# A change to a kernel

A Trainium2 kernel in raw Bass. Each change is traced through the code before it is run; then its result is given, and at the end why.

## The inputs

The reference program's inputs, by name, type and shape:

~~~text
x: float32 [64, 128, 256]
adj: float32 [64, 128, 128]
nodemask: float32 [64, 128]
L0_gnn_Wqk: float32 [256, 512]
L0_gnn_Wv: float32 [256, 256]
L1_gnn_W1: float32 [512, 256]
L1_gnn_b1: float32 [512]
L1_gnn_gamma: float32 [512]
L1_gnn_beta: float32 [512]
L1_gnn_W2: float32 [256, 512]
L1_gnn_b2: float32 [256]
~~~

## The kernel

This version passes the check below. Parts that the changes do not touch are left out, as marked.

~~~python
from contextlib import ExitStack
import concourse.bass as bass
from concourse import mybir
ALU = mybir.AluOpType
ACT = mybir.ActivationFunctionType
F32 = mybir.dt.float32
F32R = mybir.dt.float32r
AX_X = mybir.AxisListType.X
P = 128
EPS = 1e-5
class Group:
    def __init__(self, it, k):
        self.n = it * 2 + k
        self.half = it + k // 2
        self.par = k % 2
def wait(eng, sem, value):
    if isinstance(value, int) and value <= 0:
        return
    eng.wait_ge(sem, value)
def plain(eng, sem):
    eng.wait_ge(sem, 1)
def build_program(nc, x, adj, nodemask, Wqk, Wv, W1, b1, gamma, beta, W2, b2, out):
    B, N, D = x.shape
    DH = W1.shape[0]
    GR = 4
    NG = B // GR
    DC = D // P
    HC = DH // P
    GN = GR * N
    W2N = D + 2
    assert N == P and DC == 2 and HC == 4 and GN == 512 and NG % 2 == 0
    with ExitStack() as ctx:
        def sb(name, shape, dt=F32):
            return ctx.enter_context(nc.sbuf_tensor(name, shape, dt))
        def sem(name):
            return ctx.enter_context(nc.semaphore(name))
        ident = sb("ident", [P, P])
        neg_half = sb("neg_half", [P, GR])
        ones_mean = sb("ones_mean", [P, P])
        b2_rows = sb("b2_rows", [P, D])
        cbeta = sb("cbeta", [P, D])
        vec_rows = sb("vec_rows", [3 * HC, P])
        vec_cols = sb("vec_cols", [P, 3 * HC])
        m_hi, m_lo = sb("m_hi", [P, DC, D], F32R), sb("m_lo", [P, DC, D], F32R)
        wv_hi, wv_lo = sb("wv_hi", [P, DC, D], F32R), sb("wv_lo", [P, DC, D], F32R)
        w1_hi, w1_lo = sb("w1_hi", [P, DC, DH], F32R), sb("w1_lo", [P, DC, DH], F32R)
        w2_hi, w2_lo = sb("w2_hi", [P, HC, W2N], F32R), sb("w2_lo", [P, HC, W2N], F32R)
# ... lines 48 to 52 left out
        xt = sb("xt", [P, DC, GN])
        xt_hi, xt_lo = sb("xt_hi", [P, DC, GN], F32R), sb("xt_lo", [P, DC, GN], F32R)
# ... lines 55 to 107 left out
        wqk_raw = sb("wqk_raw", [P, DC, 2 * D])
        wv_raw = sb("wv_raw", [P, DC, D])
        w1_raw = sb("w1_raw", [P, HC, D])
        w2_raw = sb("w2_raw", [P, DC, DH])
        wq_t = h[:, 0, :].rearrange("p (a d) -> p a d", a=DC)
        wk_t = h[:, 1, :].rearrange("p (a d) -> p a d", a=DC)
        w2_t = sq[:, 0:2, :].rearrange("p a (b d) -> p (a b) d", d=D)
        w2_g = sq[:, 2:4, :].rearrange("p a (b d) -> p (a b) d", d=D)
        w2_c = h[:, 2:4, :].rearrange("p a (b d) -> p (a b) d", d=D)
        beta_rows = xt[:, 0, :].rearrange("p (a d) -> p a d", a=HC)
        ps = ctx.enter_context(nc.psum_tensor("ps", [P, 8, 512], F32))
        X_T, A_T, SMALL = (0, 2), 3, 2
        ps_xt = ps[:, 0:2, :]
# ... lines 121 to 124 left out
        W_BANK = (4, 5, 6, 7)
        ps_c2 = ps[:, 6:8, :].rearrange("p a (b d) -> p (a b) d", d=D)
        s = {name: sem(name) for name in """
            w_loaded ident_zero ident_ready consts_ready setup_tr setup_copied m_done m_hi_ready m_lo_ready
            vec_ready w2g_ready cb_done w2c_ready setup_act setup_dve
            xt_done at_done t_done s_done pt_done v_done wt_done pcol_done g_done z_done w1_done w2_done qt_done c2_done
            xt_ready xt_hi_ready xt_lo_ready tt_ready am_ready w_ready wrow_ready wmax_ready wbias_ready e_ready
            einv_ready prow_ready pcol_ready
# ... lines 133 to 138 left out
        loaded = [sem("loaded_even"), sem("loaded_odd")]
        stored = [sem("stored_even"), sem("stored_odd")]
        LOADS = 5
        block = ctx.enter_context(nc.Block())
        @block.sync
        def _(sp):
            def load(g):
                rows = bass.ds(g.n * GR, GR)
                sp.dma_start(x_in[:, g.par], x[rows].rearrange("b n d -> n b d")).then_inc(loaded[g.par], 16)
                sp.dma_start(a_in[:, g.par], adj[rows].rearrange("b n e -> n b e")).then_inc(loaded[g.par], 16)
                sp.dma_start(edge_in[:, g.par], adj[rows, 0, :].partition_broadcast(P)).then_inc(loaded[g.par], 16)
                sp.dma_start(mask_in[:, g.par], nodemask[rows].partition_broadcast(P)).then_inc(loaded[g.par], 16)
                sp.dma_start(mrow_in[:, g.par], nodemask[rows]).then_inc(loaded[g.par], 16)
            def load_over(old, new):
                wait(sp, s["mv1_ready"], old.n + 1)
                wait(sp, s["he_ready"], old.n + 1)
                load(new)
            def store(g):
                plain(sp, s["w_loaded"])
                sp.wait_ge(s["y_ready"], g.n * GR + GR)
                sp.dma_start(out[bass.ds(g.n * GR, GR)].rearrange("b n d -> n b d"), y[:, g.par]).then_inc(
                    stored[g.par], 16)
            load(Group(0, 0))
            sp.dma_start(wqk_raw[:], Wqk.rearrange("(c p) a -> p c a", p=P)).then_inc(s["w_loaded"], 16)
            sp.dma_start(wv_raw[:], Wv.rearrange("(c p) a -> p c a", p=P)).then_inc(s["w_loaded"], 16)
            sp.dma_start(w1_raw[:], W1.rearrange("(c p) a -> p c a", p=P)).then_inc(s["w_loaded"], 16)
            sp.dma_start(w2_raw[:], W2.rearrange("(c p) a -> p c a", p=P)).then_inc(s["w_loaded"], 16)
            for i, v in enumerate((b1, gamma, beta)):
                sp.dma_start(vec_rows[i * HC:(i + 1) * HC], v.rearrange("(c p) -> c p", p=P)).then_inc(
                    s["w_loaded"], 16)
            sp.dma_start(b2_rows[:], b2.partition_broadcast(P)).then_inc(s["w_loaded"], 16)
            load(Group(0, 1))
            for k in range(2):
                load_over(Group(0, k), Group(0, k + 2))
            with sp.Fori(1, NG // 2 - 1) as it:
                for k in range(2):
                    store(Group(it - 1, k))
                    load_over(Group(it, k), Group(it, k + 2))
            for k in range(NG - 4, NG):
                store(Group(0, k))
            for par in range(2):
                sp.wait_ge(stored[par], 16 * (NG // 2))
        @block.tensor
        def _(pe):
            def split_product(o, w, m, first, last):
                for j, (a, b) in enumerate(((1, 0), (0, 1), (0, 0))):
                    mm = nc.tensor.matmul(o, w[a], m[b], start=first and j == 0, stop=last and j == 2)
                return mm
            def setup():
                pe.wait_ge(s["w_loaded"], 16 * 8)
                pe.wait_ge(s["ident_ready"], 1)
                nc.tensor.transpose(ps[:, 7, 0:3 * HC], vec_rows[:], ident[0:3 * HC, 0:3 * HC]).then_inc(
                    s["setup_tr"], 1)
                for part in range(2):
                    for a in range(DC):
                        for c in range(DC):
                            mm = nc.tensor.transpose(ps[:, part, a * D + c * P:a * D + (c + 1) * P],
                                                     wqk_raw[:, c, part * D + a * P:part * D + (a + 1) * P], ident[:])
                    mm.then_inc(s["setup_tr"], 1)
                for c in range(DC):
                    for hc in range(HC):
                        mm = nc.tensor.transpose(ps[:, 3 + c, hc * P:(hc + 1) * P],
                                                 w1_raw[:, hc, c * P:(c + 1) * P], ident[:])
                mm.then_inc(s["setup_tr"], 1)
                for hc in range(HC):
                    for c in range(DC):
                        off = (hc % 2) * D + c * P
                        mm = nc.tensor.transpose(ps[:, 5 + hc // 2, off:off + P],
                                                 w2_raw[:, c, hc * P:(hc + 1) * P], ident[:])
                mm.then_inc(s["setup_tr"], 1)
                pe.wait_ge(s["setup_copied"], 2)
                for c in range(DC):
                    for a in range(DC):
                        mm = nc.tensor.matmul(ps[:, 2, c * D:(c + 1) * D], wq_t[:, a, c * P:(c + 1) * P],
                                              wk_t[:, a, :], start=a == 0, stop=a == DC - 1)
                mm.then_inc(s["m_done"], 1)
                pe.wait_ge(s["w2g_ready"], 2)
                pe.wait_ge(s["consts_ready"], 1)
                for hc in range(HC):
                    nc.tensor.matmul(ps[:, 7, 0:D], ones_mean[:], w2_g[:, hc, :], start=hc == 0, stop=hc == HC - 1)
                for hc in range(HC):
                    mm = nc.tensor.matmul(ps[:, 7, D:2 * D], beta_rows[:, hc, :], w2_t[:, hc, :],
                                          start=hc == 0, stop=hc == HC - 1)
                mm.then_inc(s["cb_done"], 1)
            def transpose_inputs(m):
                pe.wait_ge(loaded[m.par], 16 * LOADS * (m.half + 1))
                wait(pe, s["r1_ready"], m.n * GR)
                for c in range(DC):
                    for k in range(GR):
                        mm = nc.tensor.transpose(ps_xt[:, c, k * N:(k + 1) * N],
                                                 x_in[:, m.par, k, c * P:(c + 1) * P], ident[:])
                mm.then_inc(s["xt_done"], 1)
            def transpose_adj(m):
                wait(pe, s["ssq_ready"], m.n - 1)
                for k in range(GR):
                    mm = nc.tensor.transpose(ps_at[:, k, :], a_in[:, m.par, k, :], ident[:])
                mm.then_inc(s["at_done"], 1)
            def t_product(n):
                pe.wait_ge(s["xt_lo_ready"], n.n + 1)
                for co in range(DC):
                    for c in range(DC):
                        mm = split_product(ps_xt[:, co, :],
                                           (m_hi[:, c, co * P:(co + 1) * P], m_lo[:, c, co * P:(co + 1) * P]),
                                           (xt_hi[:, c, :], xt_lo[:, c, :]), c == 0, c == DC - 1)
                mm.then_inc(s["t_done"], 1)
            def s_product(n):
                pe.wait_ge(s["tt_ready"], n.n + 1)
                pe.wait_ge(s["xt_ready"], n.n + 1)
                for k in range(GR):
                    for c in range(DC):
                        mm = nc.tensor.matmul(ps_s[:, k, :], tt[:, c, k * N:(k + 1) * N], xt[:, c, k * N:(k + 1) * N],
                                              start=c == 0, stop=c == DC - 1)
                mm.then_inc(s["s_done"], 1)
            def p_transposes(n):
                pe.wait_ge(s["pn_ready"], n.n + 1)
                pe.wait_ge(s["ht_ready"], n.n + 1)
                for k in range(GR):
                    mm = nc.tensor.transpose(ps_at[:, k, :], pn[:, k, :], ident[:])
                mm.then_inc(s["pt_done"], 1)
            def v_product(n, ks):
                for k in ks:
                    for c in range(DC):
                        mm = split_product(ps_v[:, k, :], (xt_hi[:, c, k * N:(k + 1) * N],
                                                           xt_lo[:, c, k * N:(k + 1) * N]),
                                           (wv_hi[:, c, :], wv_lo[:, c, :]), c == 0, c == DC - 1)
                    mm.then_inc(s["v_done"], 1)
            def w_transpose(n):
                pe.wait_ge(s["w_ready"], n.n * GR + GR)
                nc.tensor.transpose(ps[0:GR, 2, 0:N], w_col[:], ident[:]).then_inc(s["wt_done"], 1)
            def p_transpose(n):
                plain(pe, s["ident_ready"])
                pe.wait_ge(s["prow_ready"], n.n + 1)
                nc.tensor.transpose(ps[:, 2, N:N + GR], p_row[:], ident[0:GR, 0:GR]).then_inc(s["pcol_done"], 1)
            def g_product(n):
                pe.wait_ge(s["rr_ready"], n.n + 1)
                pe.wait_ge(s["pcol_ready"], n.n + 1)
                for k in range(GR):
                    mm = nc.tensor.matmul(ps_s[:, k, :], ht[:, k, :], rr[:, k, :], start=True, stop=True)
                mm.then_inc(s["g_done"], 1)
# ... lines 278 to 308 left out
            def q_transposes(g):
                pe.wait_ge(s["q_ready"], g.n + 1)
                for k in range(GR):
                    mm = nc.tensor.transpose(ps_at[:, k, :], q[:, k * N:(k + 1) * N], ident[:])
                mm.then_inc(s["qt_done"], 1)
            def c2_product(g):
                for k in range(GR):
                    pe.wait_ge(s["u_ready"], g.n * GR + k + 1)
                    mm = nc.tensor.matmul(ps_c2[:, k, :], gp[:, g.par, k, :], u[:, k, :], start=True, stop=True)
                mm.then_inc(s["c2_done"], 1)
            def step(g, n, m, last):
                if g:
                    z_product(g)
                if n:
                    t_product(n)
                if last:
                    c2_product(last)
                if g:
                    w1_product(g)
                if n:
                    s_product(n)
                    p_transposes(n)
                    v_product(n, (0, 1))
                    w_transpose(n)
                    v_product(n, (2, 3))
                if g:
                    w2_product(g, 0)
                if n:
                    p_transpose(n)
                if g:
                    w2_product(g, 1)
                    w2_product(g, 2)
                    if n:
                        pe.wait_ge(s["rr_ready"], n.n + 1)
                    else:
                        pe.wait_ge(s["ssq_ready"], g.n)
                    q_transposes(g)
                    w2_product(g, 3)
                if m:
                    transpose_inputs(m)
                if n:
                    g_product(n)
                if m:
                    transpose_adj(m)
            setup()
            pe.wait_ge(s["setup_act"], 1)
            pe.wait_ge(s["setup_dve"], 1)
            transpose_inputs(Group(0, 0))
            transpose_adj(Group(0, 0))
            step(None, Group(0, 0), Group(0, 1), None)
            step(Group(0, 0), Group(0, 1), Group(0, 2), None)
            step(Group(0, 1), Group(0, 2), Group(0, 3), Group(0, 0))
            with pe.Fori(1, NG // 2 - 1) as it:
# ... lines 362 to 365 left out
            c2_product(Group(0, NG - 1))
        @block.scalar
        def _(act):
            def setup():
                act.wait_ge(s["setup_tr"], 2)
                nc.scalar.copy(wq_t, ps[:, 0, :].rearrange("p (a d) -> p a d", a=DC)).then_inc(s["setup_copied"], 1)
                act.wait_ge(s["w_loaded"], 16 * 8)
                nc.scalar.copy(wv_hi[:], wv_raw[:]).then_inc(s["m_hi_ready"], 1)
                act.wait_ge(s["setup_tr"], 4)
                nc.scalar.copy(w1_hi[:], ps[:, 3:5, :]).then_inc(s["m_hi_ready"], 1)
                act.wait_ge(s["m_done"], 1)
                nc.scalar.copy(m_hi[:], ps[:, 2, :].rearrange("p (a d) -> p a d", a=DC)).then_inc(s["m_hi_ready"], 1)
                act.wait_ge(s["cb_done"], 1)
                act.wait_ge(s["w2c_ready"], 1)
                nc.scalar.copy(cbeta[:], ps[:, 7, D:2 * D]).then_inc(s["m_hi_ready"], 1)
                nc.scalar.copy(w2_hi[:, :, 0:D], w2_c).then_inc(s["setup_act"], 1)
            def zt_high(g):
                act.wait_ge(s["z_done"], g.n + 1)
                nc.scalar.copy(zt_hi[:], ps_zt).then_inc(s["zt_hi_ready"], 1)
            def t_copy(n):
                act.wait_ge(s["t_done"], n.n + 1)
                nc.scalar.copy(tt[:], ps_xt).then_inc(s["tt_ready"], 1)
            def hidden(g):
                for hc in range(HC):
                    act.wait_ge(s["w1_done"], g.n * HC + hc + 1)
                    if hc == 0:
                        wait(act, s["h_lo_ready"], g.n * HC)
                    nc.scalar.activation(h[:, hc, :], ps[:, W_BANK[hc], :], ACT.Relu,
                                         bias=vec_cols[:, hc:hc + 1]).then_inc(s["h_ready"], 1)
                    act.wait_ge(s["h_ready"], g.n * HC + hc + 1)
                    nc.scalar.copy(h_hi[:, hc, :], h[:, hc, :]).then_inc(s["h_hi_ready"], 1)
                wait(act, s["q1_ready"], g.n)
                nc.scalar.activation(sq[:], h[:], ACT.Square).then_inc(s["sq_ready"], 1)
            def final_norm(g):
                act.wait_ge(s["nmr_ready"], g.n + 1)
                wait(act, stored[g.par], 16 * g.half)
                for k in range(GR):
                    nc.scalar.activation(y[:, g.par, k, :], f[:, k, :], ACT.Identity, bias=nmr[:, k:k + 1],
                                         scale=rstd2[:, k:k + 1]).then_inc(s["y_ready"], 1)
            def softmax_exp(n):
                act.wait_ge(s["wbias_ready"], n.n + 1)
                nc.scalar.activation(e_row[:], w_row[:], ACT.Exp, bias=w_bias[:], scale=1.0 / 16.0,
                                     accum_out=e_sum[:]).then_inc(s["e_ready"], 1)
            def u_copy(g):
                for k in range(GR):
                    act.wait_ge(s["w2_done"], g.n * GR + k + 1)
                    if k == 0:
                        wait(act, s["u_ready"], g.n * GR)
                    nc.scalar.copy(u0[:, k, :], ps[:, W_BANK[k], 0:W2N]).then_inc(s["u0_ready"], 1)
            def g_copy(n):
                act.wait_ge(s["g_done"], n.n + 1)
                wait(act, s["c2_done"], n.n - 1)
                nc.scalar.copy(gp[:, n.par], ps_s).then_inc(s["gp_ready"], 1)
            def xt_copy(m):
                act.wait_ge(s["xt_done"], m.n + 1)
                nc.scalar.copy(xt[:], ps_xt).then_inc(s["xt_ready"], 1)
            def xt_high(m):
                act.wait_ge(s["xt_ready"], m.n + 1)
                nc.scalar.copy(xt_hi[:], xt[:]).then_inc(s["xt_hi_ready"], 1)
            def step(g, n, m, last):
                if g:
                    zt_high(g)
                if n:
                    t_copy(n)
                if g:
                    hidden(g)
                if n:
                    softmax_exp(n)
                if last:
                    final_norm(last)
                if g:
                    u_copy(g)
                if m:
                    xt_copy(m)
                if n:
                    g_copy(n)
                if m:
                    xt_high(m)
            setup()
            xt_copy(Group(0, 0))
            xt_high(Group(0, 0))
            step(None, Group(0, 0), Group(0, 1), None)
            step(Group(0, 0), Group(0, 1), Group(0, 2), None)
            step(Group(0, 1), Group(0, 2), Group(0, 3), Group(0, 0))
            with act.Fori(1, NG // 2 - 1) as it:
# ... lines 451 to 455 left out
        @block.vector
        def _(dve):
            V = nc.vector
            def setup():
                dve.wait_ge(s["setup_tr"], 1)
                V.tensor_copy(vec_cols[:], ps[:, 7, 0:3 * HC]).then_inc(s["vec_ready"], 1)
                dve.wait_ge(s["setup_tr"], 3)
                V.tensor_copy(wk_t, ps[:, 1, :].rearrange("p (a d) -> p a d", a=DC)).then_inc(s["setup_copied"], 1)
                dve.wait_ge(s["setup_tr"], 5)
                dve.wait_ge(s["vec_ready"], 1)
                dve.wait_ge(s["consts_ready"], 1)
                V.tensor_copy(w2_t, ps[:, 5:7, :].rearrange("p a (b d) -> p (a b) d", d=D)).then_inc(s["w2g_ready"], 1)
                for hc in range(HC):
                    V.tensor_scalar(beta_rows[:, hc, :], ones_mean[:], vec_cols[:, 2 * HC + hc:2 * HC + hc + 1],
                                    float(DH), ALU.mult, ALU.mult)
                for hc in range(HC):
                    off = (hc % 2) * D
                    ins = V.tensor_scalar(w2_g[:, hc, :], ps[:, 5 + hc // 2, off:off + D],
                                          vec_cols[:, HC + hc:HC + hc + 1], None, ALU.mult)
                ins.then_inc(s["w2g_ready"], 1)
                dve.wait_ge(s["m_hi_ready"], 2)
                V.tensor_tensor(wv_lo[:], wv_raw[:], wv_hi[:].bitcast(F32), ALU.subtract)
                V.tensor_tensor(w1_lo[:], ps[:, 3:5, :], w1_hi[:].bitcast(F32), ALU.subtract)
                dve.wait_ge(s["m_hi_ready"], 3)
                V.tensor_tensor(m_lo[:], ps[:, 2, :].rearrange("p (a d) -> p a d", a=DC), m_hi[:].bitcast(F32),
                                ALU.subtract)
                dve.wait_ge(s["cb_done"], 1)
                dve.wait_ge(s["w2g_ready"], 2)
                V.tensor_tensor(w2_c, w2_g, ps[:, 7, 0:D].unsqueeze(1).to_broadcast([P, HC, D]),
                                ALU.subtract).then_inc(s["w2c_ready"], 1)
                dve.wait_ge(s["setup_act"], 1)
                dve.wait_ge(s["w2c_ready"], 1)
                V.tensor_tensor(w2_lo[:, :, 0:D], w2_c, w2_hi[:, :, 0:D].bitcast(F32),
                                ALU.subtract).then_inc(s["setup_dve"], 1)
            def xt_low(m):
                dve.wait_ge(s["xt_hi_ready"], m.n + 1)
                V.tensor_tensor(xt_lo[:], xt[:], xt_hi[:].bitcast(F32), ALU.subtract).then_inc(s["xt_lo_ready"], 1)
            def final_stats(g):
                dve.wait_ge(s["c2_done"], g.n + 1)
                dve.wait_ge(s["base_ready"], g.n + 1)
# ... lines 496 to 498 left out
                for k in range(GR):
                    ins = V.bn_stats(st2[:, k, :], f[:, k, :])
                ins.then_inc(s["st2_ready"], 1)
                plain(dve, s["vec_ready"])
                dve.wait_ge(s["st2_ready"], g.n + 1)
                for k in range(GR):
                    ins = V.bn_aggr(mv2[:, k, :], st2[:, k, :])
                ins.then_inc(s["mv2_ready"], 1)
                dve.wait_ge(s["mv2_ready"], g.n + 1)
                V.tensor_scalar(ve2[:], mv2[:, :, 1], EPS, None, ALU.add).then_inc(s["ve2_ready"], 1)
            def final_bias(g):
                dve.wait_ge(s["rstd2_ready"], g.n + 1)
                V.scalar_tensor_tensor(out=nmr[:], in0=mv2[:, :, 0], scalar=-1.0, in1=rstd2[:], op0=ALU.mult,
                                       op1=ALU.mult).then_inc(s["nmr_ready"], 1)
            def zt_low(g):
                dve.wait_ge(s["zt_hi_ready"], g.n + 1)
                V.tensor_tensor(zt_lo[:], ps_zt, zt_hi[:].bitcast(F32), ALU.subtract).then_inc(s["zt_lo_ready"], 1)
            def incidence(n):
                dve.wait_ge(loaded[n.par], 16 * LOADS * (n.half + 1))
                wait(dve, s["pn_ready"], n.n)
                V.tensor_scalar(hn[:], a_in[:, n.par], 0.0, None, ALU.not_equal).then_inc(s["hn_ready"], 1)
                dve.wait_ge(s["at_done"], n.n + 1)
                wait(dve, s["g_done"], n.n)
                V.tensor_scalar(ht[:], ps_at, 0.0, None, ALU.not_equal).then_inc(s["ht_ready"], 1)
                dve.wait_ge(s["ht_ready"], n.n + 1)
                V.tensor_reduce(cnt[:], ht[:], AX_X, ALU.add).then_inc(s["cnt_ready"], 1)
                dve.wait_ge(s["cnt_ready"], n.n + 1)
                V.tensor_scalar(cnt1[:], cnt[:], 1.0, None, ALU.max).then_inc(s["cnt1_ready"], 1)
                dve.wait_ge(s["cnt1_ready"], n.n + 1)
                V.reciprocal(be[:], cnt1[:]).then_inc(s["be_ready"], 1)
# ... lines 529 to 543 left out
            def dots(n):
                dve.wait_ge(s["am_ready"], n.n + 1)
                dve.wait_ge(s["s_done"], n.n + 1)
                for k in range(GR):
                    V.tensor_tensor_reduce(dot_junk[:, k, :], ps_s[:, k, :], am[:, k, :], 1.0, 0.0, ALU.mult, ALU.add,
                                           w_col[:, k:k + 1]).then_inc(s["w_ready"], 1)
            def r_scale(n):
                dve.wait_ge(s["pt_done"], n.n + 1)
                dve.wait_ge(s["be_ready"], n.n + 1)
                V.tensor_tensor(rr[:], ps_at, be[:].unsqueeze(2).to_broadcast([P, GR, N]),
                                ALU.mult).then_inc(s["rr_ready"], 1)
            def softmax_max(n):
                dve.wait_ge(s["wt_done"], n.n + 1)
                V.tensor_tensor(w_row[:], ps[0:GR, 2, 0:N], mrow_in[:, n.par], ALU.mult).then_inc(s["wrow_ready"], 1)
                dve.wait_ge(s["wrow_ready"], n.n + 1)
                V.tensor_reduce(w_max[:], w_row[:], AX_X, ALU.max).then_inc(s["wmax_ready"], 1)
                dve.wait_ge(s["wmax_ready"], n.n + 1)
                V.tensor_scalar(w_bias[:], w_max[:], -1.0 / 16.0, None, ALU.mult).then_inc(s["wbias_ready"], 1)
            def softmax_scale(n):
                dve.wait_ge(s["e_ready"], n.n + 1)
                V.reciprocal(e_inv[:], e_sum[:]).then_inc(s["einv_ready"], 1)
                dve.wait_ge(s["einv_ready"], n.n + 1)
                V.tensor_scalar(p_row[:], e_row[:], e_inv[:], None, ALU.mult).then_inc(s["prow_ready"], 1)
# ... lines 567 to 575 left out
            def x1_stats(n):
                for k in range(GR):
                    dve.wait_ge(s["r1_ready"], n.n * GR + k + 1)
                    V.bn_stats(st1[:, k, :], r1[:, k, :]).then_inc(s["st1_ready"], 1)
# ... lines 580 to 587 left out
            def x1_apply(n):
                dve.wait_ge(s["rstd1_ready"], n.n + 1)
                wait(dve, s["base_ready"], n.n - 1)
                for k in range(GR):
                    V.tensor_scalar(x1[:, n.par, k, :], r1[:, k, :], mv1[:, k, 0:1], rstd1[:, k:k + 1],
                                    ALU.subtract, ALU.mult).then_inc(s["x1_ready"], 1)
# ... lines 594 to 605 left out
            def u_rows(g):
                dve.wait_ge(s["rs_ready"], g.n + 1)
                wait(dve, s["c2_done"], g.n)
                for k in range(GR):
                    V.scalar_tensor_tensor(out=u[:, k, :], in0=u0[:, k, 0:D], scalar=rs[:, k:k + 1], in1=cbeta[:],
                                           op0=ALU.mult, op1=ALU.add).then_inc(s["u_ready"], 1)
            def step(g, n, m, last):
                if g:
                    zt_low(g)
                if n:
                    incidence(n)
                if last:
                    final_stats(last)
                if g:
                    hidden_low(g, 0)
                if n:
                    degrees(n)
                if g:
                    for hc in range(1, HC):
                        hidden_low(g, hc)
                if last:
                    final_bias(last)
                if n:
                    dots(n)
                    r_scale(n)
                    softmax_max(n)
                    softmax_scale(n)
                    residual(n)
                    x1_stats(n)
                    x1_aggregate(n)
                if g:
                    square_sums(g)
                if n:
                    x1_apply(n)
                if g:
                    hidden_stats(g)
                if m:
                    xt_low(m)
                if g:
                    u_rows(g)
            setup()
            xt_low(Group(0, 0))
            step(None, Group(0, 0), Group(0, 1), None)
            step(Group(0, 0), Group(0, 1), Group(0, 2), None)
            step(Group(0, 1), Group(0, 2), Group(0, 3), Group(0, 0))
            with dve.Fori(1, NG // 2 - 1) as it:
# ... lines 652 to 658 left out
        def _(pool):
            Q = nc.gpsimd
            def setup():
                Q.memset(ident[:], 0.0).then_inc(s["ident_zero"], 1)
                pool.wait_ge(s["ident_zero"], 1)
                Q.affine_select(out=ident[:], in_=ident[:], compare_op=ALU.not_equal, fill=1.0, base=0,
                                pattern=[[-1, P]], channel_multiplier=1).then_inc(s["ident_ready"], 1)
                Q.memset(neg_half[:], -0.5)
                Q.memset(w2_hi[:, :, D:W2N].bitcast(F32), 1.0 / DH)
                Q.memset(w2_lo[:, :, D:W2N].bitcast(F32), 0.0)
                Q.memset(ones_mean[:], 1.0 / DH).then_inc(s["consts_ready"], 1)
                pool.wait_ge(s["consts_ready"], 1)
            def masked_adj(n):
                pool.wait_ge(loaded[n.par], 16 * LOADS * (n.half + 1))
                wait(pool, s["w_ready"], n.n * GR)
                Q.tensor_tensor(am[:], a_in[:, n.par], mask_in[:, n.par], ALU.mult).then_inc(s["am_ready"], 1)
            def base_rows(g):
                pool.wait_ge(s["x1_ready"], g.n * GR + GR)
                Q.tensor_tensor(base0[:], x1[:, g.par], b2_rows[:].unsqueeze(1).to_broadcast([P, GR, D]),
                                ALU.add).then_inc(s["base0_ready"], 1)
                pool.wait_ge(s["base0_ready"], g.n + 1)
                wait(pool, s["f_ready"], g.n)
                Q.tensor_tensor(base[:], base0[:], x1[:, g.par], ALU.add).then_inc(s["base_ready"], 1)
            def final_rstd(g):
                pool.wait_ge(s["ve2_ready"], g.n + 1)
                wait(pool, s["y_ready"], g.n * GR)
                Q.tensor_tensor(rstd2[:], ve2[:], neg_half[:], ALU.pow).then_inc(s["rstd2_ready"], 1)
            def edge_weights(n):
                pool.wait_ge(s["hn_ready"], n.n + 1)
                wait(pool, s["deg_ready"], n.n)
                Q.tensor_tensor(he[:], hn[:], edge_in[:, n.par], ALU.mult).then_inc(s["he_ready"], 1)
            def scaled_incidence(n):
                pool.wait_ge(s["dn_ready"], n.n + 1)
                wait(pool, s["pt_done"], n.n)
                Q.tensor_tensor(pn[:], hn[:], dn[:].unsqueeze(2).to_broadcast([P, GR, N]),
                                ALU.mult).then_inc(s["pn_ready"], 1)
            def square_blocks(g):
                pool.wait_ge(s["sq_ready"], g.n + 1)
                Q.tensor_tensor(q1[:], sq[:, 0:2, :], sq[:, 2:4, :], ALU.add).then_inc(s["q1_ready"], 1)
                pool.wait_ge(s["q1_ready"], g.n + 1)
                wait(pool, s["qt_done"], g.n)
                Q.tensor_tensor(q[:], q1[:, 0, :], q1[:, 1, :], ALU.add).then_inc(s["q_ready"], 1)
            def hidden_rstd(g):
                pool.wait_ge(s["hve_ready"], g.n + 1)
                wait(pool, s["u_ready"], g.n * GR)
                Q.tensor_tensor(rs[:], hve[:], neg_half[:], ALU.pow).then_inc(s["rs_ready"], 1)
            def x1_rstd(n):
                pool.wait_ge(s["ve1_ready"], n.n + 1)
                Q.tensor_tensor(rstd1[:], ve1[:], neg_half[:], ALU.pow).then_inc(s["rstd1_ready"], 1)
            def step(g, n, last):
                if n:
                    masked_adj(n)
                    edge_weights(n)
                    scaled_incidence(n)
                if last:
                    final_rstd(last)
                if g:
                    base_rows(g)
                    square_blocks(g)
                if n:
                    x1_rstd(n)
                if g:
                    hidden_rstd(g)
            setup()
            pool.wait_ge(s["w_loaded"], 16 * 8)
            step(None, Group(0, 0), None)
            step(Group(0, 0), Group(0, 1), None)
            step(Group(0, 1), Group(0, 2), Group(0, 0))
            with pool.Fori(1, NG // 2 - 1) as it:
                for k in range(2):
# ... lines 729 to 732 left out
_INS = ['x', 'adj', 'nodemask', 'L0_gnn_Wqk', 'L0_gnn_Wv', 'L1_gnn_W1', 'L1_gnn_b1', 'L1_gnn_gamma', 'L1_gnn_beta',
        'L1_gnn_W2', 'L1_gnn_b2']
def kernel(**inputs):
# ... lines 736 to 741 left out
    for name in _INS:
        a = _np.ascontiguousarray(inputs[name])
        arrays[f"in_{name}"] = a
        args.append(nc.dram_tensor(f"in_{name}", a.shape, _mybir.dt.from_np(a.dtype), kind="ExternalInput").ap())
    shape = inputs['x'].shape
    args.append(nc.dram_tensor("out_x", shape, _mybir.dt.float32, kind="ExternalOutput").ap())
# ... lines 748 to 751 left out
~~~

## The check

Each version is built for the chip and then run in the instruction-level simulator with its race detector on. The run must end, and the outputs must be finite and agree with the reference within bounds. A version can fail by a data race, a semaphore race, a deadlock, NaN or inf, wrong values, a read of memory that it has not written, or a refusal by the build. The simulator fills memory that was never written with NaN and refuses most reads of bytes that still belong to an earlier tile.

## Change 1, to the kernel above

~~~diff
--- before.py
+++ after.py
@@ -114,7 +114,7 @@
         w2_t = sq[:, 0:2, :].rearrange("p a (b d) -> p (a b) d", d=D)
         w2_g = sq[:, 2:4, :].rearrange("p a (b d) -> p (a b) d", d=D)
         w2_c = h[:, 2:4, :].rearrange("p a (b d) -> p (a b) d", d=D)
-        beta_rows = xt[:, 0, :].rearrange("p (a d) -> p a d", a=HC)
+        beta_rows = f[:, 0:2, :].rearrange("p a (b d) -> p (a b) d", d=P)
         ps = ctx.enter_context(nc.psum_tensor("ps", [P, 8, 512], F32))
         X_T, A_T, SMALL = (0, 2), 3, 2
         ps_xt = ps[:, 0:2, :]
@@ -125,8 +125,9 @@
         W_BANK = (4, 5, 6, 7)
         ps_c2 = ps[:, 6:8, :].rearrange("p a (b d) -> p (a b) d", d=D)
         s = {name: sem(name) for name in """
-            w_loaded ident_zero ident_ready consts_ready setup_tr setup_copied m_done m_hi_ready m_lo_ready
-            vec_ready w2g_ready cb_done w2c_ready setup_act setup_dve
+            wqk_loaded wv_loaded w12_loaded ident_zero ident_ready consts_ready setup_tr setup_copied m_done
+            m_hi_ready m_lo_ready wv_hi_ready wv_lo_ready w1_hi_ready w1_lo_ready w2_hi_ready w2_lo_ready
+            vec_ready w2t_ready w2g_ready cb_done w2c_ready cbeta_ready
             xt_done at_done t_done s_done pt_done v_done wt_done pcol_done g_done z_done w1_done w2_done qt_done c2_done
             xt_ready xt_hi_ready xt_lo_ready tt_ready am_ready w_ready wrow_ready wmax_ready wbias_ready e_ready
             einv_ready prow_ready pcol_ready
@@ -154,19 +155,11 @@
                 wait(sp, s["he_ready"], old.n + 1)
                 load(new)
             def store(g):
-                plain(sp, s["w_loaded"])
+                plain(sp, loaded[0])
                 sp.wait_ge(s["y_ready"], g.n * GR + GR)
                 sp.dma_start(out[bass.ds(g.n * GR, GR)].rearrange("b n d -> n b d"), y[:, g.par]).then_inc(
                     stored[g.par], 16)
             load(Group(0, 0))
-            sp.dma_start(wqk_raw[:], Wqk.rearrange("(c p) a -> p c a", p=P)).then_inc(s["w_loaded"], 16)
-            sp.dma_start(wv_raw[:], Wv.rearrange("(c p) a -> p c a", p=P)).then_inc(s["w_loaded"], 16)
-            sp.dma_start(w1_raw[:], W1.rearrange("(c p) a -> p c a", p=P)).then_inc(s["w_loaded"], 16)
-            sp.dma_start(w2_raw[:], W2.rearrange("(c p) a -> p c a", p=P)).then_inc(s["w_loaded"], 16)
-            for i, v in enumerate((b1, gamma, beta)):
-                sp.dma_start(vec_rows[i * HC:(i + 1) * HC], v.rearrange("(c p) -> c p", p=P)).then_inc(
-                    s["w_loaded"], 16)
-            sp.dma_start(b2_rows[:], b2.partition_broadcast(P)).then_inc(s["w_loaded"], 16)
             load(Group(0, 1))
             for k in range(2):
                 load_over(Group(0, k), Group(0, k + 2))
@@ -184,40 +177,48 @@
                 for j, (a, b) in enumerate(((1, 0), (0, 1), (0, 0))):
                     mm = nc.tensor.matmul(o, w[a], m[b], start=first and j == 0, stop=last and j == 2)
                 return mm
-            def setup():
-                pe.wait_ge(s["w_loaded"], 16 * 8)
+            def wqk_transposes():
                 pe.wait_ge(s["ident_ready"], 1)
-                nc.tensor.transpose(ps[:, 7, 0:3 * HC], vec_rows[:], ident[0:3 * HC, 0:3 * HC]).then_inc(
-                    s["setup_tr"], 1)
+                pe.wait_ge(s["wqk_loaded"], 16)
                 for part in range(2):
                     for a in range(DC):
                         for c in range(DC):
-                            mm = nc.tensor.transpose(ps[:, part, a * D + c * P:a * D + (c + 1) * P],
+                            mm = nc.tensor.transpose(ps[:, 4 + part, a * D + c * P:a * D + (c + 1) * P],
                                                      wqk_raw[:, c, part * D + a * P:part * D + (a + 1) * P], ident[:])
                     mm.then_inc(s["setup_tr"], 1)
+            def m_product():
+                pe.wait_ge(s["setup_copied"], 2)
+                for c in range(DC):
+                    for a in range(DC):
+                        mm = nc.tensor.matmul(ps[:, 6, c * D:(c + 1) * D], wq_t[:, a, c * P:(c + 1) * P],
+                                              wk_t[:, a, :], start=a == 0, stop=a == DC - 1)
+                mm.then_inc(s["m_done"], 1)
+            def w1_transposes():
+                pe.wait_ge(s["w12_loaded"], 16 * 6)
+                nc.tensor.transpose(ps[:, 7, 0:3 * HC], vec_rows[:], ident[0:3 * HC, 0:3 * HC]).then_inc(
+                    s["setup_tr"], 1)
                 for c in range(DC):
                     for hc in range(HC):
-                        mm = nc.tensor.transpose(ps[:, 3 + c, hc * P:(hc + 1) * P],
+                        mm = nc.tensor.transpose(ps[:, 4 + c, hc * P:(hc + 1) * P],
                                                  w1_raw[:, hc, c * P:(c + 1) * P], ident[:])
                 mm.then_inc(s["setup_tr"], 1)
+            def w2_transposes():
+                pe.wait_ge(s["vec_ready"], 1)
                 for hc in range(HC):
                     for c in range(DC):
                         off = (hc % 2) * D + c * P
-                        mm = nc.tensor.transpose(ps[:, 5 + hc // 2, off:off + P],
+                        mm = nc.tensor.transpose(ps[:, 6 + hc // 2, off:off + P],
                                                  w2_raw[:, c, hc * P:(hc + 1) * P], ident[:])
                 mm.then_inc(s["setup_tr"], 1)
-                pe.wait_ge(s["setup_copied"], 2)
-                for c in range(DC):
-                    for a in range(DC):
-                        mm = nc.tensor.matmul(ps[:, 2, c * D:(c + 1) * D], wq_t[:, a, c * P:(c + 1) * P],
-                                              wk_t[:, a, :], start=a == 0, stop=a == DC - 1)
-                mm.then_inc(s["m_done"], 1)
-                pe.wait_ge(s["w2g_ready"], 2)
+            def w2_constants():
+                pe.wait_ge(s["w1_lo_ready"], 1)
+                pe.wait_ge(s["w2t_ready"], 1)
+                pe.wait_ge(s["w2g_ready"], 1)
                 pe.wait_ge(s["consts_ready"], 1)
                 for hc in range(HC):
-                    nc.tensor.matmul(ps[:, 7, 0:D], ones_mean[:], w2_g[:, hc, :], start=hc == 0, stop=hc == HC - 1)
+                    nc.tensor.matmul(ps[:, 4, 0:D], ones_mean[:], w2_g[:, hc, :], start=hc == 0, stop=hc == HC - 1)
                 for hc in range(HC):
-                    mm = nc.tensor.matmul(ps[:, 7, D:2 * D], beta_rows[:, hc, :], w2_t[:, hc, :],
+                    mm = nc.tensor.matmul(ps[:, 5, 0:D], beta_rows[:, hc, :], w2_t[:, hc, :],
                                           start=hc == 0, stop=hc == HC - 1)
                 mm.then_inc(s["cb_done"], 1)
             def transpose_inputs(m):
@@ -227,23 +228,24 @@
                     for k in range(GR):
                         mm = nc.tensor.transpose(ps_xt[:, c, k * N:(k + 1) * N],
                                                  x_in[:, m.par, k, c * P:(c + 1) * P], ident[:])
-                mm.then_inc(s["xt_done"], 1)
+                    mm.then_inc(s["xt_done"], 1)
             def transpose_adj(m):
                 wait(pe, s["ssq_ready"], m.n - 1)
                 for k in range(GR):
                     mm = nc.tensor.transpose(ps_at[:, k, :], a_in[:, m.par, k, :], ident[:])
                 mm.then_inc(s["at_done"], 1)
             def t_product(n):
-                pe.wait_ge(s["xt_lo_ready"], n.n + 1)
-                for co in range(DC):
-                    for c in range(DC):
+                pe.wait_ge(s["xt_ready"], n.n * DC + DC)
+                for c in range(DC):
+                    pe.wait_ge(s["xt_lo_ready"], n.n * DC + c + 1)
+                    for co in range(DC):
                         mm = split_product(ps_xt[:, co, :],
                                            (m_hi[:, c, co * P:(co + 1) * P], m_lo[:, c, co * P:(co + 1) * P]),
                                            (xt_hi[:, c, :], xt_lo[:, c, :]), c == 0, c == DC - 1)
                 mm.then_inc(s["t_done"], 1)
             def s_product(n):
                 pe.wait_ge(s["tt_ready"], n.n + 1)
-                pe.wait_ge(s["xt_ready"], n.n + 1)
+                pe.wait_ge(s["xt_ready"], n.n * DC + DC)
                 for k in range(GR):
                     for c in range(DC):
                         mm = nc.tensor.matmul(ps_s[:, k, :], tt[:, c, k * N:(k + 1) * N], xt[:, c, k * N:(k + 1) * N],
@@ -344,18 +346,32 @@
                         pe.wait_ge(s["ssq_ready"], g.n)
                     q_transposes(g)
                     w2_product(g, 3)
+                if n:
+                    g_product(n)
                 if m:
                     transpose_inputs(m)
-                if n:
-                    g_product(n)
-                if m:
                     transpose_adj(m)
-            setup()
-            pe.wait_ge(s["setup_act"], 1)
-            pe.wait_ge(s["setup_dve"], 1)
-            transpose_inputs(Group(0, 0))
-            transpose_adj(Group(0, 0))
-            step(None, Group(0, 0), Group(0, 1), None)
+            first = Group(0, 0)
+            wqk_transposes()
+            transpose_inputs(first)
+            transpose_adj(first)
+            m_product()
+            pe.wait_ge(s["m_lo_ready"], 1)
+            t_product(first)
+            w1_transposes()
+            s_product(first)
+            w2_transposes()
+            p_transposes(first)
+            pe.wait_ge(s["wv_lo_ready"], 1)
+            v_product(first, (0, 1))
+            w_transpose(first)
+            v_product(first, (2, 3))
+            w2_constants()
+            p_transpose(first)
+            g_product(first)
+            transpose_inputs(Group(0, 1))
+            transpose_adj(Group(0, 1))
+            pe.wait_ge(s["w2_lo_ready"], 1)
             step(Group(0, 0), Group(0, 1), Group(0, 2), None)
             step(Group(0, 1), Group(0, 2), Group(0, 3), Group(0, 0))
             with pe.Fori(1, NG // 2 - 1) as it:
@@ -366,19 +382,6 @@
             c2_product(Group(0, NG - 1))
         @block.scalar
         def _(act):
-            def setup():
-                act.wait_ge(s["setup_tr"], 2)
-                nc.scalar.copy(wq_t, ps[:, 0, :].rearrange("p (a d) -> p a d", a=DC)).then_inc(s["setup_copied"], 1)
-                act.wait_ge(s["w_loaded"], 16 * 8)
-                nc.scalar.copy(wv_hi[:], wv_raw[:]).then_inc(s["m_hi_ready"], 1)
-                act.wait_ge(s["setup_tr"], 4)
-                nc.scalar.copy(w1_hi[:], ps[:, 3:5, :]).then_inc(s["m_hi_ready"], 1)
-                act.wait_ge(s["m_done"], 1)
-                nc.scalar.copy(m_hi[:], ps[:, 2, :].rearrange("p (a d) -> p a d", a=DC)).then_inc(s["m_hi_ready"], 1)
-                act.wait_ge(s["cb_done"], 1)
-                act.wait_ge(s["w2c_ready"], 1)
-                nc.scalar.copy(cbeta[:], ps[:, 7, D:2 * D]).then_inc(s["m_hi_ready"], 1)
-                nc.scalar.copy(w2_hi[:, :, 0:D], w2_c).then_inc(s["setup_act"], 1)
             def zt_high(g):
                 act.wait_ge(s["z_done"], g.n + 1)
                 nc.scalar.copy(zt_hi[:], ps_zt).then_inc(s["zt_hi_ready"], 1)
@@ -417,11 +420,12 @@
                 wait(act, s["c2_done"], n.n - 1)
                 nc.scalar.copy(gp[:, n.par], ps_s).then_inc(s["gp_ready"], 1)
             def xt_copy(m):
-                act.wait_ge(s["xt_done"], m.n + 1)
-                nc.scalar.copy(xt[:], ps_xt).then_inc(s["xt_ready"], 1)
-            def xt_high(m):
-                act.wait_ge(s["xt_ready"], m.n + 1)
-                nc.scalar.copy(xt_hi[:], xt[:]).then_inc(s["xt_hi_ready"], 1)
+                for c in range(DC):
+                    act.wait_ge(s["xt_done"], m.n * DC + c + 1)
+                    nc.scalar.copy(xt[:, c, :], ps_xt[:, c, :]).then_inc(s["xt_ready"], 1)
+                for c in range(DC):
+                    act.wait_ge(s["xt_ready"], m.n * DC + c + 1)
+                    nc.scalar.copy(xt_hi[:, c, :], xt[:, c, :]).then_inc(s["xt_hi_ready"], 1)
             def step(g, n, m, last):
                 if g:
                     zt_high(g)
@@ -435,16 +439,37 @@
                     final_norm(last)
                 if g:
                     u_copy(g)
+                if n:
+                    g_copy(n)
                 if m:
                     xt_copy(m)
-                if n:
-                    g_copy(n)
-                if m:
-                    xt_high(m)
-            setup()
-            xt_copy(Group(0, 0))
-            xt_high(Group(0, 0))
-            step(None, Group(0, 0), Group(0, 1), None)
+            act.dma_start(wqk_raw[:], Wqk.rearrange("(c p) a -> p c a", p=P)).then_inc(s["wqk_loaded"], 16)
+            act.dma_start(wv_raw[:], Wv.rearrange("(c p) a -> p c a", p=P)).then_inc(s["wv_loaded"], 16)
+            for i, v in enumerate((b1, gamma, beta)):
+                act.dma_start(vec_rows[i * HC:(i + 1) * HC], v.rearrange("(c p) -> c p", p=P)).then_inc(
+                    s["w12_loaded"], 16)
+            act.dma_start(w1_raw[:], W1.rearrange("(c p) a -> p c a", p=P)).then_inc(s["w12_loaded"], 16)
+            act.dma_start(w2_raw[:], W2.rearrange("(c p) a -> p c a", p=P)).then_inc(s["w12_loaded"], 16)
+            act.dma_start(b2_rows[:], b2.partition_broadcast(P)).then_inc(s["w12_loaded"], 16)
+            first = Group(0, 0)
+            act.wait_ge(s["setup_tr"], 1)
+            nc.scalar.copy(wq_t, ps[:, 4, :].rearrange("p (a d) -> p a d", a=DC)).then_inc(s["setup_copied"], 1)
+            xt_copy(first)
+            act.wait_ge(s["m_done"], 1)
+            nc.scalar.copy(m_hi[:], ps[:, 6, :].rearrange("p (a d) -> p a d", a=DC)).then_inc(s["m_hi_ready"], 1)
+            act.wait_ge(s["wv_loaded"], 16)
+            nc.scalar.copy(wv_hi[:], wv_raw[:]).then_inc(s["wv_hi_ready"], 1)
+            t_copy(first)
+            act.wait_ge(s["setup_tr"], 4)
+            nc.scalar.copy(w1_hi[:], ps[:, 4:6, :]).then_inc(s["w1_hi_ready"], 1)
+            softmax_exp(first)
+            act.wait_ge(s["cb_done"], 1)
+            nc.scalar.copy(cbeta[:], ps[:, 5, 0:D]).then_inc(s["cbeta_ready"], 1)
+            g_copy(first)
+            xt_copy(Group(0, 1))
+            act.wait_ge(s["consts_ready"], 1)
+            act.wait_ge(s["w2c_ready"], 1)
+            nc.scalar.copy(w2_hi[:, :, 0:D], w2_c).then_inc(s["w2_hi_ready"], 1)
             step(Group(0, 0), Group(0, 1), Group(0, 2), None)
             step(Group(0, 1), Group(0, 2), Group(0, 3), Group(0, 0))
             with act.Fori(1, NG // 2 - 1) as it:
@@ -456,40 +481,41 @@
         @block.vector
         def _(dve):
             V = nc.vector
-            def setup():
-                dve.wait_ge(s["setup_tr"], 1)
-                V.tensor_copy(vec_cols[:], ps[:, 7, 0:3 * HC]).then_inc(s["vec_ready"], 1)
-                dve.wait_ge(s["setup_tr"], 3)
-                V.tensor_copy(wk_t, ps[:, 1, :].rearrange("p (a d) -> p a d", a=DC)).then_inc(s["setup_copied"], 1)
+            def wv_low():
+                dve.wait_ge(s["wv_hi_ready"], 1)
+                V.tensor_tensor(wv_lo[:], wv_raw[:], wv_hi[:].bitcast(F32), ALU.subtract).then_inc(s["wv_lo_ready"], 1)
+            def w1_low():
+                dve.wait_ge(s["w1_hi_ready"], 1)
+                V.tensor_tensor(w1_lo[:], ps[:, 4:6, :], w1_hi[:].bitcast(F32), ALU.subtract).then_inc(
+                    s["w1_lo_ready"], 1)
+            def w2_copies():
                 dve.wait_ge(s["setup_tr"], 5)
                 dve.wait_ge(s["vec_ready"], 1)
                 dve.wait_ge(s["consts_ready"], 1)
-                V.tensor_copy(w2_t, ps[:, 5:7, :].rearrange("p a (b d) -> p (a b) d", d=D)).then_inc(s["w2g_ready"], 1)
                 for hc in range(HC):
                     V.tensor_scalar(beta_rows[:, hc, :], ones_mean[:], vec_cols[:, 2 * HC + hc:2 * HC + hc + 1],
                                     float(DH), ALU.mult, ALU.mult)
+                V.tensor_copy(w2_t, ps[:, 6:8, :].rearrange("p a (b d) -> p (a b) d", d=D)).then_inc(s["w2t_ready"], 1)
                 for hc in range(HC):
                     off = (hc % 2) * D
-                    ins = V.tensor_scalar(w2_g[:, hc, :], ps[:, 5 + hc // 2, off:off + D],
+                    ins = V.tensor_scalar(w2_g[:, hc, :], ps[:, 6 + hc // 2, off:off + D],
                                           vec_cols[:, HC + hc:HC + hc + 1], None, ALU.mult)
                 ins.then_inc(s["w2g_ready"], 1)
-                dve.wait_ge(s["m_hi_ready"], 2)
-                V.tensor_tensor(wv_lo[:], wv_raw[:], wv_hi[:].bitcast(F32), ALU.subtract)
-                V.tensor_tensor(w1_lo[:], ps[:, 3:5, :], w1_hi[:].bitcast(F32), ALU.subtract)
-                dve.wait_ge(s["m_hi_ready"], 3)
-                V.tensor_tensor(m_lo[:], ps[:, 2, :].rearrange("p (a d) -> p a d", a=DC), m_hi[:].bitcast(F32),
-                                ALU.subtract)
+            def w2_centred():
                 dve.wait_ge(s["cb_done"], 1)
-                dve.wait_ge(s["w2g_ready"], 2)
-                V.tensor_tensor(w2_c, w2_g, ps[:, 7, 0:D].unsqueeze(1).to_broadcast([P, HC, D]),
+                dve.wait_ge(s["w2g_ready"], 1)
+                V.tensor_tensor(w2_c, w2_g, ps[:, 4, 0:D].unsqueeze(1).to_broadcast([P, HC, D]),
                                 ALU.subtract).then_inc(s["w2c_ready"], 1)
-                dve.wait_ge(s["setup_act"], 1)
+            def w2_low():
+                dve.wait_ge(s["w2_hi_ready"], 1)
                 dve.wait_ge(s["w2c_ready"], 1)
                 V.tensor_tensor(w2_lo[:, :, 0:D], w2_c, w2_hi[:, :, 0:D].bitcast(F32),
-                                ALU.subtract).then_inc(s["setup_dve"], 1)
+                                ALU.subtract).then_inc(s["w2_lo_ready"], 1)
             def xt_low(m):
-                dve.wait_ge(s["xt_hi_ready"], m.n + 1)
-                V.tensor_tensor(xt_lo[:], xt[:], xt_hi[:].bitcast(F32), ALU.subtract).then_inc(s["xt_lo_ready"], 1)
+                for c in range(DC):
+                    dve.wait_ge(s["xt_hi_ready"], m.n * DC + c + 1)
+                    V.tensor_tensor(xt_lo[:, c, :], xt[:, c, :], xt_hi[:, c, :].bitcast(F32),
+                                    ALU.subtract).then_inc(s["xt_lo_ready"], 1)
             def final_stats(g):
                 dve.wait_ge(s["c2_done"], g.n + 1)
                 dve.wait_ge(s["base_ready"], g.n + 1)
@@ -643,9 +669,32 @@
                     xt_low(m)
                 if g:
                     u_rows(g)
-            setup()
-            xt_low(Group(0, 0))
-            step(None, Group(0, 0), Group(0, 1), None)
+            first = Group(0, 0)
+            dve.wait_ge(s["setup_tr"], 2)
+            V.tensor_copy(wk_t, ps[:, 5, :].rearrange("p (a d) -> p a d", a=DC)).then_inc(s["setup_copied"], 1)
+            xt_low(first)
+            dve.wait_ge(s["m_hi_ready"], 1)
+            V.tensor_tensor(m_lo[:], ps[:, 6, :].rearrange("p (a d) -> p a d", a=DC), m_hi[:].bitcast(F32),
+                            ALU.subtract).then_inc(s["m_lo_ready"], 1)
+            incidence(first)
+            wv_low()
+            dve.wait_ge(s["setup_tr"], 3)
+            V.tensor_copy(vec_cols[:], ps[:, 7, 0:3 * HC]).then_inc(s["vec_ready"], 1)
+            degrees(first)
+            w1_low()
+            dots(first)
+            r_scale(first)
+            softmax_max(first)
+            w2_copies()
+            softmax_scale(first)
+            residual(first)
+            x1_stats(first)
+            x1_aggregate(first)
+            w2_centred()
+            x1_apply(first)
+            xt_low(Group(0, 1))
+            w2_low()
+            dve.wait_ge(s["cbeta_ready"], 1)
             step(Group(0, 0), Group(0, 1), Group(0, 2), None)
             step(Group(0, 1), Group(0, 2), Group(0, 3), Group(0, 0))
             with dve.Fori(1, NG // 2 - 1) as it:
@@ -713,15 +762,15 @@
                 if last:
                     final_rstd(last)
                 if g:
+                    square_blocks(g)
+                if n:
+                    x1_rstd(n)
+                if g:
+                    hidden_rstd(g)
                     base_rows(g)
-                    square_blocks(g)
-                if n:
-                    x1_rstd(n)
-                if g:
-                    hidden_rstd(g)
             setup()
-            pool.wait_ge(s["w_loaded"], 16 * 8)
             step(None, Group(0, 0), None)
+            pool.wait_ge(s["w12_loaded"], 16 * 6)
             step(Group(0, 0), Group(0, 1), None)
             step(Group(0, 1), Group(0, 2), Group(0, 0))
             with pool.Fori(1, NG // 2 - 1) as it:
~~~

### Trace

1. Hunks in order.
 - `beta_rows` moves from `xt[:, 0, :]` to `f[:, 0:2, :]`.
 - `w_loaded`, `setup_act` and `setup_dve` go; eleven semaphores are added.
 - `store` waits on `loaded[0]`; the eight weight DMAs move to ACT.
 - PE setup is cut into pieces on banks 4 to 7 and interleaved with group 0. `xt_done`, `xt_ready`, `xt_hi_ready` and `xt_lo_ready` now count two per group. `t_product` swaps its loops. `g_product` precedes `transpose_inputs`.
 - ACT and DVE get hand-laid prologues; ACT's `g_copy` precedes `xt_copy`.
 - Pool moves `base_rows` last and waits on `w12_loaded` later.

2. Names and views. Each new semaphore (`wqk_loaded` to `cbeta_ready`) is in the list; the net is eight more. `f[:, k, :]` goes to `bn_stats` with GR blocks, so `f[:, 0:2, :]` split at d=P gives [P, 4, 128], what `beta_rows[:, hc, :]` needs. f's declaration is left out. Its first group write is in `final_stats` (partly left out), reached on DVE after `w2_centred` waited `cb_done`, so PE's reads of `beta_rows` are over.

3. Does the store's `eng.wait_ge(sem, 1)` race with loads in flight? At loop trip 1, SP has passed `wait(sp, s["mv1_ready"], old.n + 1)` for groups 0 and 1. That chain runs through PE's `pe.wait_ge(loaded[m.par], 16 * LOADS * (m.half + 1))`, so `loaded[0]` is already at least 80. Group 2's DMAs may be adding 16s, but 1 was reached by ordered increments, and no transfer's completion is inferred from it. The data order comes from `y_ready`. The real counts are 80, 160 and so on, and the load after each is issued only once the former was consumed. No ambiguity follows.

4. Weight loads. `w12_loaded` gets three vectors, w1, w2 and b2: 6 × 16 = 96, and PE and Pool wait `16 * 6`. `wqk_loaded` and `wv_loaded` have one DMA each and are waited at 16. The Trainium skill's DMA page says only the full count proves that the data landed; each wait is for the full count. ACT issues HWDGE copies legally, with no cast.

5. `setup_tr` values: wq 1, wk 2, vectors 3, w1 4, w2 5. ACT waits 1 before bank 4, DVE 2 before bank 5, DVE 3 before bank 7, ACT 4 before banks 4:6, DVE 5 before 6:8. All match.

6. Are the setup banks reused too early?
 - Bank 6: `m_product` writes; ACT reads, then DVE. PE's `pe.wait_ge(s["m_lo_ready"], 1)` precedes `w2_transposes`.
 - Banks 4 and 5: w1 transposes follow `setup_copied` >= 2. `w2_constants` waits `w1_lo_ready`, and `w1_low` itself waited ACT's `w1_hi_ready`.
 - Bank 7: the vector read raises `vec_ready`, waited in `w2_transposes`.
 - Banks 4 and 5 again: DVE reads bank 4 in `w2_centred`, ACT reads bank 5 for cbeta. ACT's cbeta copy precedes its w2_hi copy, DVE waits `w2_hi_ready`, and PE waits `w2_lo_ready` before the first full step. The PSUM page warns of two engines on one bank and quadrant; ACT's reads for `m_hi` and `w1_hi` and DVE's reads of the same banks for `m_lo` and `w1_lo` are chained by the `_hi_ready` semaphores.

7. `t_product` with c outside: order (c0,co0), (c0,co1), (c1,co0), (c1,co1). Start falls on the first of the three products at c=0 for each co. `ps_xt[:, co, :]` is bank co, and the PSUM page limits the clear to the written bank, so the two open sums do not disturb each other. Writing bank 1 at c=0 would overwrite unread transposes, but `pe.wait_ge(s["xt_ready"], n.n * DC + DC)` needs 2 for group 0.

8. Halved counts. Group 0: `xt_done` 1, 2; ACT waits 1, 2; `xt_ready` 1, 2; `xt_hi_ready` 1, 2; DVE gives `xt_lo_ready` 1, 2. Group 1: 3, 4. Group 5: 11, 12. Group NG-1 ends at 2·NG, equal to PE's last wait. PE may write bank 1 while ACT copies bank 0; these differ. Overwriting xt[:, 0] at `xt_done` 3 follows PE's `s_product` and `v_product` in PE order, and DVE's old xt read came before `t_product` through `xt_lo_ready`.

9. Deadlock walk of the prologue.
 - PE gives transposes 1, 2, then xt_done 1, 2 and at_done 1, before waiting `setup_copied`. ACT copies wq, then xt; DVE copies wk, then runs `xt_low`. m_done, m_hi and m_lo follow, then t_done.
 - PE gives 3 and 4; ACT gives tt_ready, then w1_hi. DVE's incidence, `wv_low`, vec_cols and degrees (partly left out) need nothing later than PE's 3.
 - PE: s_done, then tr 5 after vec_ready, pt_done after pn_ready. DVE: w1_low, dots, r_scale, then `softmax_max` needs wt_done, which needs only w_ready 4 and wv_lo.
 - `w2_copies` comes after it and before `softmax_scale`; PE's `w2_constants` waits it, then waits prow. ACT's `softmax_exp` precedes its `cb_done` wait, so e_ready does not hang on cb_done.
 - g_done, `xt_copy` of group 1, w2_hi, DVE's `xt_low`, then `w2_low`: no cycle. Residual is partly left out.

10. Scratch lifetime. w2_c is h[:, 2:4]; `hidden(0)` overwrites h only after PE's w1 products, which follow `w2_lo_ready`. w2_t and w2_g in sq were read before cb_done and w2c_ready. vec_cols reaches ACT's bias through vec_ready, PE, cb_done. cbeta reaches `u_rows` through `cbeta_ready`. b2_rows reaches `base_rows` by Pool's `w12_loaded` wait. The 1/DH columns of w2_hi reach PE by `consts_ready` in `w2_constants`.

11. `g_product` before `transpose_inputs`: it keeps waits `rr_ready` and `pcol_ready`; the r1 wait stays with banks 0 and 1. The precise bank of `ps_s` is left out; the next `s_product` waits `tt_ready`, issued by ACT after `g_copy`.

12. Pool reorder: `base_rows(1)` waits `f_ready` >= 1, given by `final_stats(0)` early in that DVE step, which needs only base_ready 1 from the previous Pool step. `x1_apply(2)` needs base_ready 1, also earlier. `x1_rstd(n)` waits `ve1_ready`, after DVE's x1_apply(n-1). No cycle arises, and x1's parity slot stays guarded.

13. Weighing: no fault followed to an end. The riskiest new access is reuse of banks 4 to 7 amid group 0, closed by `pe.wait_ge(s["w2_lo_ready"], 1)` with the `w1_lo_ready` and `vec_ready` waits. Residual risk lies in aliases in unprinted declarations and in the detector's view of the store's wait on `loaded[0]`. The forecast is a pass.

Verdict before the run: it passes the check (chance of passing: 83 in 100).

### Result

The version passed the check.

## Why change 1 passed

A near version failed with a data race:

~~~text
PsumBankConflict: PSUM bank conflict (core 0): PE WRITE(ps) and the earlier Activation READ(ps) both use PSUM bank 1, partitions 0-31, and nothing orders them: the earlier instruction is Activation instruction #45 and engine PE is only synchronized with Activation instructions through #44.
Prior Instruction I-1517 : ACT TensorCopy wait:S[xt_done]>=6 out=[dt.float32@xt_set+512:[[1024, 128], [1, 512]]] in=[dt.float32@ps_set+512:[[4096, 128], [1, 512]]]  update:S[xt_ready]++1
[cut]
~~~

From that version to this one:

~~~diff
--- before.py
+++ after.py
@@ -236,4 +236,5 @@
                 mm.then_inc(s["at_done"], 1)
             def t_product(n):
+                pe.wait_ge(s["xt_ready"], n.n * DC + DC)
                 for c in range(DC):
                     pe.wait_ge(s["xt_lo_ready"], n.n * DC + c + 1)
@@ -423,4 +424,5 @@
                     act.wait_ge(s["xt_done"], m.n * DC + c + 1)
                     nc.scalar.copy(xt[:, c, :], ps_xt[:, c, :]).then_inc(s["xt_ready"], 1)
+                for c in range(DC):
                     act.wait_ge(s["xt_ready"], m.n * DC + c + 1)
                     nc.scalar.copy(xt_hi[:, c, :], xt[:, c, :]).then_inc(s["xt_hi_ready"], 1)
~~~

The tight spot is bank 1 in `t_product`. With `c` now outside `co` and only the `xt_lo_ready` wait, its first pass could write `ps_xt[:, 1, :]` as soon as the `c` = 0 half of `xt_lo` is ready. In the near version ACT may then still be copying that bank's transposes into `xt[:, 1, :]`. The line `pe.wait_ge(s["xt_ready"], n.n * DC + DC)` holds PE until both copies are done: 2 for group 0, 6 for group 2.

The near version lacked that wait, and ACT finished half 0 before copying half 1. Its message names the ACT copy with `S[xt_done]>=6`, which is group 2, `c` = 1 (2·2 + 1 + 1). It reads `ps` at element offset 512, bank 1, and is ACT #45. PE was synchronized only through #44, likely the `xt_hi` copy of half 0, reached through `xt_hi_ready` and `xt_lo_ready`.

This version also puts both `xt` copies before both `xt_hi` copies. Either edit alone is not run. The rule, from the message and the PSUM page, is that two engines may not use one bank and quadrant unordered. In the kernel before change 1, one `xt_copy` covered both banks ahead of a single `xt_lo_ready`.

On a chip. No chip run of this version is shown, and a pass in the simulator leaves that open.

The trace in hindsight. The forecast was right. Step 7 decided it: it saw the overwrite of bank 1 and closed it with the `xt_ready` wait, recounted as 2 for group 0.

Step 12 is false in "which needs only base_ready 1": `final_stats` also waits `dve.wait_ge(s["c2_done"], g.n + 1)`, so `c2_done` 1. PE's `c2_product` raises it, and its `u_ready` waits are met by `u_rows(0)` in the previous DVE step, so no cycle arises.

Step 9 is false in "needs only w_ready 4 and wv_lo": PE also passes `vec_ready`, `pn_ready` and `ht_ready` first. Those are met, so no deadlock.

Step 13 ranked banks 4 to 7 riskiest; the near run shows bank 1. Steps 2, 9 and 11 lean partly on left-out lines, and the bank of `ps_v` went unchecked. The pass settles these doubts for the simulator only.

To carry over. When a copy out of PSUM is split into per-bank halves and the consumer matmul loop is reordered, check that the first write to each bank waits for that bank's own copy, not only for the half of the operand it reads.
